# A change to a kernel

A Trainium2 kernel in Tile for eight cores. Each change is traced through the code before it is run; then its result is given, and at the end why.

## The inputs

From the reference program:

~~~python
kernel_name = 'mk_adaln_d1_jaxref_r8_3c0ce7'
~~~

The reference program's inputs, by name, type and shape, before any split over the cores:

~~~text
L0_attn_hidden_states: bfloat16 [1, 2048, 256]
L0_attn_in_proj_w: bfloat16 [1024, 256]
L0_attn_conv_w: bfloat16 [512, 1, 4]
L0_attn_conv_b: bfloat16 [512]
L0_attn_x_proj_w: bfloat16 [160, 512]
L0_attn_dt_proj_w: bfloat16 [512, 128]
L0_attn_dt_proj_b: bfloat16 [512]
L0_attn_A_log: bfloat16 [512, 16]
L0_attn_D: bfloat16 [512]
L0_attn_out_proj_w: bfloat16 [256, 512]
L0_ffn_gate_w: bfloat16 [64, 256]
L0_ffn_gu_w: bfloat16 [64, 128, 256]
L0_ffn_dp_w: bfloat16 [64, 256, 64]
L0_ffn_sh_gate_w: bfloat16 [64, 256]
L0_ffn_sh_up_w: bfloat16 [64, 256]
L0_ffn_sh_down_w: bfloat16 [256, 64]
L0_ffn_sh_gate1_w: bfloat16 [1, 256]
L0_c: bfloat16 [1, 256]
L0_wmod: bfloat16 [256, 1536]
~~~

## The kernel

This version passes the check below. Lines that stand in the diff are not repeated here, as marked.

~~~python
import concourse.bass as bass
from concourse import mybir
from contextlib import ExitStack
F = mybir.ActivationFunctionType
A = mybir.AluOpType
AX = mybir.AxisListType
f32 = mybir.dt.float32
bf = mybir.dt.bfloat16
hf = mybir.dt.float16
# ... lines 10 to 19 stand in the diff
        "L0_ffn_gu_w": (X, None, None),
        "L0_ffn_dp_w": (X, None, None),
        "L0_attn_A_log": (X, None),
        "L0_attn_D": (X,),
    }
def kernel(tc, ins, outs):
    nc = tc.nc
    out = outs[0]
    v, s, g_, pe = nc.vector, nc.scalar, nc.gpsimd, nc.tensor
    x_in = ins["L0_attn_hidden_states"]
    pid = nc.partition_id()
    with ExitStack() as st:
        cst = st.enter_context(tc.sbuf_pool(name="cst", bufs=1))
        dram = st.enter_context(tc.tile_pool(name="dram", bufs=1, space=bass.MemoryType.DRAM))
        frx = ExitStack()
        fr = frx.enter_context(tc.sbuf_pool(name="fr", bufs=1))
        def T(shape, dt, name):
# ... lines 37 to 43 stand in the diff
        Bb = T([128, 8, 256], hf, "Bb")
        Cb = T([128, 8, 256], hf, "Cb")
# ... lines 46 to 52 stand in the diff
        xh = FT([4, 256], bf, "xh")
        nc.sync.dma_start(out=xh[:], in_=x_in[0, bass.ds((pid * 256 + 2044) % 2048, 4), :])
        c_t = FT([128, 2], bf, "c_t")
        nc.scalar.dma_start(out=c_t[:], in_=ins["L0_c"][:, :].rearrange("o (k p) -> p (o k)", p=128))
        wmod = FT([128, 2, 1536], bf, "wmod")
        wmv = ins["L0_wmod"][:, :].rearrange("(k p) m -> p k m", p=128)
        nc.scalar.dma_start(out=wmod[:, :, 0:512], in_=wmv[:, :, 0:512])
        ipw = FT([128, 2, 4, 256], bf, "ipw")
        nc.sync.dma_start(out=ipw[:], in_=ins["L0_attn_in_proj_w"][:, :].rearrange("(t p m) h -> p t m h", t=2, m=4))
        xw = ins["L0_attn_x_proj_w"]
        xpw = FT([128, 512], bf, "xpw")
        nc.sync.dma_start(out=xpw[:], in_=xw[0:128, :])
        xpb = FT([32, 512], bf, "xpb")
        nc.sync.dma_start(out=xpb[:], in_=xw[128:160, :])
        dpw = FT([128, 4, 128], bf, "dpw")
        nc.sync.dma_start(out=dpw[:], in_=ins["L0_attn_dt_proj_w"][:, :].rearrange("(p m) r -> p m r", m=4))
        nc.sync.dma_start(out=wmod[:, :, 512:1536], in_=wmv[:, :, 512:1536])
        gun = FT([128, 4, 2, 256], bf, "gun")
        guv = ins["L0_ffn_gu_w"][:, :, :].rearrange("(p e) (t i) h -> t e i p h", e=2, t=2)
        for t in range(2):
            for e in range(2):
                nc.sync.dma_start(out=gun[64 * e:64 * e + 64, :, t, :], in_=guv[t, e])
        dpn = FT([128, 2, 8, 64], bf, "dpn")
        for m in range(2):
            nc.sync.dma_start(out=dpn[:, m], in_=ins["L0_ffn_dp_w"][:, 128 * m:128 * m + 128, :].rearrange("e p i -> p e i"))
        opw = FT([128, 2, 512], bf, "opw")
        nc.sync.dma_start(out=opw[:], in_=ins["L0_attn_out_proj_w"][:, :].rearrange("(m p) c -> p m c", p=128))
        xb = T([128, 3, 256], bf, "xb")
        xv = x_in[0, :, :].rearrange("(c r j) f -> r j c f", c=4, r=8)
        for h in range(2):
            nc.sync.dma_start(out=xb[64 * h:64 * h + 64, 0:1, :], in_=xv[bass.ds(pid, 1), :, h:h + 1, :].squeeze(0))
            nc.sync.dma_start(out=xb[64 * h:64 * h + 64, 1:3, :], in_=xv[bass.ds(pid, 1), :, 2:4, :].squeeze(0))
        idf = T([128, 128], f32, "idf")
        g_.memset(idf[:], 0.0)
        mhalf = T([128, 4], f32, "mhalf")
        g_.memset(mhalf[:], -0.5)
# ... lines 89 to 109 stand in the diff
        s.activation(dum[:], mhalf[:, 0:1], F.Silu)
        idb = T([128, 128], bf, "idb")
# ... lines 112 to 117 stand in the diff
            sm = sems.pop(0)
            inc = cc.remote_dma_broadcast_einops(dst, src, remote_sem=sm, **kw)
            cc.wait_inc(sm, inc, acquire=[dst])
        PAT = "R (S a) b c -> S (a b) R c"
        AG = "R p f -> S p R f"
        fps = ExitStack()
        pp = fps.enter_context(tc.psum_pool(name="ps0", bufs=1))
        ppt = fps.enter_context(tc.psum_pool(name="pst", bufs=2))
        ppf = fps.enter_context(tc.psum_pool(name="psf", bufs=4))
        def trans(srcs, idn=idb):
            p = ppt.tile([128, 1024], bf, name="ptr")
            o = 0
            for a, M, K in srcs:
                pe.transpose(p[0:M, o:o + K], a, idn[0:K, 0:K])
                o += K
            return p
# ... lines 134 to 141 stand in the diff
        v.bn_stats(st6[0:4, 2, :], xh[:])
# ... lines 143 to 165 stand in the diff
            pm = pp.tile([128, 8, 3], f32, name="pm")
            for m in range(lo, hi):
# ... lines 168 to 200 stand in the diff
        for h in range(2):
            p = fp()
            for mm in range(2):
                m = 2 * h + mm
                for k in range(2):
                    pe.matmul(p[:, 256 * mm:256 * mm + 256], ipT[:, 1, k, 128 * m:128 * m + 128], hT[:, k, 4:260], start=(k == 0), stop=(k == 1))
# ... lines 207 to 236 stand in the diff
            pe.matmul(px[:, 0:256], xpT[:, k, :], us[:, k, :], start=(k == 0), stop=(k == 3))
        dtr = FT([128, 256], hf, "dtr")
        v.tensor_copy(dtr[:], px[:, 0:256])
        pbc = fp()
        Bl = FT([128, 256], hf, "Bl")
        Cl = FT([128, 256], hf, "Cl")
        for q in range(2):
            for k in range(4):
                pe.matmul(pbc[:, 256 * q:256 * q + 256], xbT[:, k, 128 * q:128 * q + 128], us[:, k, :], start=(k == 0), stop=(k == 3))
        for h in range(2):
            p = fp()
            for mm in range(2):
                m = 2 * h + mm
                pe.matmul(p[:, 256 * mm:256 * mm + 256], dtbv[:, m, :], on1b[:], start=True, stop=False)
                pe.matmul(p[:, 256 * mm:256 * mm + 256], dtT[:, 128 * m:128 * m + 128], dtr[:], start=False, stop=True)
            s.activation(dt[:, 2 * h:2 * h + 2, :].rearrange("p m t -> p (m t)"), p[:], F.Softplus)
        v.tensor_scalar(Bl[:], pbc[:, 0:256], 1.0 / 32.0, None, A.mult)
        xch(Bb[:], Bl[:], repeat=AG)
        xch(dt_r[:], dt[:], rearrange=PAT)
# ... lines 256 to 276 stand in the diff
        mn = FT([128, 16], f32, "mn")
        v.tensor_reduce(mn[:], idf[:].rearrange("p (d n) -> p n d", n=16), axis=AX.X, op=A.add)
        stk = T([128, 64], f32, "stk")
        v.tensor_tensor(stk[:], idf[:, 0:64], idf[:, 64:128], A.add)
        alh = FT([64, 16], hf, "alh")
        v.tensor_copy(alh[:], al[:])
        pA = pp.tile([128, 8, 16], f32, name="pm")
        for g in range(8):
            pe.matmul(pA[:, g, :], sel[:, 128 * g:128 * g + 128], alh[:], start=True, stop=True)
        am = FT([128, 8, 16], f32, "am")
        v.tensor_tensor(am[:], pA[:], mn[:].unsqueeze(1).broadcast_to([128, 8, 16]), A.mult)
        alc = FT([128, 8], f32, "alc")
        v.tensor_reduce(alc[:], am[:], axis=AX.X, op=A.add)
        ae = FT([128, 8], f32, "ae")
        s.activation(ae[:], alc[:], F.Exp)
        Acol = T([128, 8], f32, "Acol")
        v.tensor_scalar(Acol[:], ae[:], -1.0, None, A.mult)
        dDf = FT([64, 1], f32, "dDf")
# ... lines 295 to 300 stand in the diff
        gab = []
        for i, q in enumerate((2, 5)):
            t1 = FT([128, 2], f32, "gt1%d" % i)
            t2 = FT([128, 2], f32, "gt2%d" % i)
            gg = T([128, 2], f32, "gg%d" % i)
            v.scalar_tensor_tensor(t1[:], mod[:, q, :], -1.0, mod[:, q, :], A.mult, A.max)
            v.tensor_scalar(t2[:], mod[:, q, :], 0.0, 2.0, A.is_ge, A.mult)
            v.tensor_scalar(t1[:], t1[:], 0.25, None, A.max)
            v.scalar_tensor_tensor(gg[:], t2[:], -1.0, t1[:], A.add, A.mult)
            gab.append(gg)
        ga, gb = gab
# ... lines 312 to 322 stand in the diff
        woT = T([64, 8, 256], bf, "woT")
        for h in range(2):
            p = trans([(og[:, m, 64 * R:64 * R + 64], 64, 128) for R in range(4 * h, 4 * h + 4) for m in range(2)])
            (s.copy if h else v.tensor_copy)(woT[:, 4 * h:4 * h + 4, :].rearrange("p r h -> p (r h)"), p[0:64, :])
        gwT = T([128, 2, 65], f32, "gwT")
        shT = T([128, 2, 128], bf, "shT")
        p = ppt.tile([128, 1024], bf, name="ptr")
        for k in range(2):
            pe.transpose(p[:, 66 * k:66 * k + 65], gwn[:, 128 * k:128 * k + 128], idb[0:65, 0:65])
            pe.transpose(p[:, 256 + 128 * k:384 + 128 * k], shn[:, 128 * k:128 * k + 128], idb[:])
        for k in range(2):
            s.copy(gwT[:, k, :], p[:, 66 * k:66 * k + 65])
        s.copy(shT[:].rearrange("p k m -> p (k m)"), p[:, 256:512])
        sdg = FT([128, 2, 64], bf, "sdg")
        for m in range(2):
            v.tensor_scalar(sdg[:, m, :], sdn[:, m, :], gb[:, m:m + 1], None, A.mult)
        sdT = T([64, 256], bf, "sdT")
        p = trans([(sdg[:, m, :], 64, 128) for m in range(2)])
        s.copy(sdT[:], p[0:64, 0:256])
        fps.close()
        Bf = Bb[:].rearrange("p r t -> p (r t)")
        Cf = Cb[:].rearrange("p r t -> p (r t)")
        dtf = dt_r[:].rearrange("p r t -> p (r t)")
        usf = us_r[:].rearrange("p r t -> p (r t)")
        sgf = sg_r[:].rearrange("p r t -> p (r t)")
        frx.close()
        sx = ExitStack()
        sp = st.enter_context(tc.sbuf_pool(name="sc", bufs=3))
        ap_ = st.enter_context(tc.sbuf_pool(name="ap", bufs=LA + 1))
        bp = st.enter_context(tc.sbuf_pool(name="bp", bufs=4))
        hp = st.enter_context(tc.sbuf_pool(name="hp", bufs=10))
        dtep = st.enter_context(tc.sbuf_pool(name="dtep", bufs=2))
        mo = st.enter_context(tc.sbuf_pool(name="mo", bufs=1))
        mo2 = st.enter_context(tc.sbuf_pool(name="mo2", bufs=2))
        ppm = st.enter_context(tc.psum_pool(name="psm", bufs=1))
        ppg = st.enter_context(tc.psum_pool(name="psg", bufs=3))
        ppd = st.enter_context(tc.psum_pool(name="psd", bufs=2))
# ... lines 360 to 368 stand in the diff
            dte[c] = t
        def exp_u(i):
            c, g = divmod(i, 8)
            pd = ppd.tile([128, CH], f32, name="pd")
            pe.matmul(pd[:], sel[:, 128 * g:128 * g + 128], dtf[:, c * CH:(c + 1) * CH], start=True, stop=True)
            aq[i] = ap_.tile([128, CH], f32, name="a")
            s.activation(aq[i][:], pd[:], F.Exp, scale=Acol[:, g:g + 1])
        def b_u(i):
            c, g = divmod(i, 8)
            bq[i] = bp.tile([128, CH], hf, name="b")
            g_.tensor_tensor(bq[i][:], dte[c][:, g, :], Bf[:, c * CH:(c + 1) * CH], A.mult)
        def sc_u(i):
            c, g = divmod(i, 8)
            t0, t1 = c * CH, (c + 1) * CH
            if g == 0:
                py[c] = ppy.tile([64, CH], f32, name="py")
# ... lines 385 to 397 stand in the diff
            for R in range(8):
                for h in range(2):
# ... lines 400 to 409 stand in the diff
            g_.tensor_tensor(r[:], ve[:], mhalf[:, 0:1], A.pow)
            yield
            xn2 = mo.tile([128, 256], f32, name="xn2")
            v.tensor_scalar(xn2[:], x1[:], m2[:, 0:1], r[:], A.subtract, A.mult)
            pt = ppm.tile([128, 2, 128], f32, name="po")
            for k in range(2):
                pe.transpose(pt[:, k, :], xn2[:, 128 * k:128 * k + 128], idf[:])
            h2f = mo.tile([128, 2, 128], f32, name="h2f")
            h2 = mo2.tile([128, 2, 128], hf, name="h2")
            for k in range(2):
                s.activation(h2f[:, k, :], pt[:, k, :], F.Identity, bias=mod[:, 3, k:k + 1], scale=cb1[:, k:k + 1])
            g_.tensor_copy(h2[:], h2f[:])
            yield
            pl = ppm.tile([128, 65], f32, name="po")
            for k in range(2):
# ... lines 425 to 434 stand in the diff
            s.activation(th[:], pl[:, 64:65], F.Tanh, scale=0.5)
            ex = mo.tile([128, 64], f32, name="ex")
            s.activation(ex[:], pl[:, 0:64], F.Exp, bias=nm[:])
            yield
# ... lines 439 to 449 stand in the diff
            else:
                for h in range(2):
                    hs = slice(64 * h, 64 * h + 64)
                    v.tensor_scalar(W2[hs, :, 0:4, :], em[hs, 32 * h:32 * h + 32].rearrange("t (r p e) -> t p r e", p=4, e=2), ri[hs, :], wsc, A.mult, A.mult)
            yield
            nq = 8 if big else 4
            def gu(q, t):
                pg = ppg.tile([128, 512], f32, name="pg")
                p_, r0_ = (q // 2, 4 * (q % 2)) if big else (q, 0)
# ... lines 459 to 468 stand in the diff
                pe.matmul(psh[:], h2[:, k, :], shT[:, k, :], start=(k == 0), stop=(k == 1))
            S = mo2.tile([128, 8, 512], hf, name="S")
            ssh = mo.tile([128, 64], hf, name="ssh")
            if silu:
                s.activation(ssh[:], psh[:, 0:64], F.Silu)
            else:
                s.activation(ssh[:], psh[:, 0:64], F.Tanh, scale=0.5)
            ush = mo.tile([128, 64], hf, name="ush")
            s.copy(ush[:], psh[:, 64:128])
            if not silu:
                gsh = mo.tile([128, 64], hf, name="gsh")
                v.scalar_tensor_tensor(gsh[:], ssh[:], 1.0, psh[:, 0:64], A.add, A.mult)
                ssh = gsh
            tsh = mo.tile([128, 64], bf, name="tsh")
            if silu:
                for q in range(nq):
# ... lines 485 to 491 stand in the diff
            tshT = mo.tile([64, 128], bf, name="tshT")
            s.copy(tshT[:], pst[:])
            pout = ppm.tile([128, 256], f32, name="pout")
            pe.matmul(pout[0:128 if big else 64, :], tshT[:, 0:128 if big else 64], sdT[:], start=True, stop=False)
            yield
            pend = []
            def down(q, tT):
# ... lines 499 to 508 stand in the diff
                v.tensor_tensor(t2[:], sw[:], u16[:], A.mult)
                pt2 = ppg.tile([128, 4, 128], bf, name="pg")
# ... lines 511 to 517 stand in the diff
                if q < nq:
                    if silu:
                        sq = S[:, q, :]
                    else:
                        pg = gu(q, 0)
                        tq = mo2.tile([128, 512], hf, name="tq")
                        s.activation(tq[:], pg[:], F.Tanh, scale=0.5)
                        s_ = mo2.tile([128, 512], hf, name="s_")
                        v.scalar_tensor_tensor(s_[:], tq[:], 1.0, pg[:], A.add, A.mult)
                        sq = s_[:]
                    pu = gu(q, 1)
                    u16 = mo2.tile([128, 512], hf, name="u16")
                    s.copy(u16[:], pu[:])
                    Wq = (W2[:, q // 2, 4 * (q % 2):4 * (q % 2) + 4, :] if big else W2[:, q, 0:4, :]).rearrange("p r e -> p (r e)")
                    sw = mo2.tile([128, 512], hf, name="sw")
                    g_.tensor_tensor(sw[:].rearrange("p (e i) -> p e i", i=64), sq.rearrange("p (e i) -> p e i", i=64),
                                     Wq.unsqueeze(2).broadcast_to([128, 8, 64]), A.mult)
                nd = None
                if m_ is not None:
                    nd = (m_[0], mid(*m_))
                if d_ is not None:
                    down(*d_)
                d_ = nd
                m_ = (q, sw, u16) if q < nq else None
                yield
            ob = mo2.tile([128, 256], bf, name="ob")
            if big:
                v.tensor_tensor(ob[:], pout[:], x1[:], A.add)
                src = ob[:]
            else:
                of = mo.tile([128, 256], f32, name="of")
                v.scalar_tensor_tensor(of[:], x1[:], 0.5, pout[:], A.mult, A.add)
                pf = ppm.tile([64, 256], f32, name="po")
                pe.matmul(pf[:], stk[:], of[:], start=True, stop=True)
                v.tensor_copy(ob[0:64, :], pf[:])
                src = ob[0:64, :]
            xch(o_r[b][:], src, repeat=AG)
            if big:
                for h in range(2):
# ... lines 557 to 586 stand in the diff
~~~

## The check

Each version is built for the chip and then run in the instruction-level simulator with its race detector on. The run must end, and the outputs must be finite and agree with the reference within bounds. A version can fail by a data race, a semaphore race, a deadlock, NaN or inf, wrong values, a read of memory that it has not written, or a refusal by the build. The simulator fills memory that was never written with NaN and refuses most reads of bytes that still belong to an earlier tile. Tile gives a tile its slot at its first write; tiles of one tag take their slots in the order in which the code first writes them, while other ready work may be reordered; a deadlock over slots is found when the kernel is built. The race detector takes semaphore waits and drains, with what follows from them, as order. Queue order serves between TensorE's matmuls and transposes, except in the row-tile case below; on another engine it does not order a compute instruction's write after an earlier compute instruction's read, whatever the distance. It also counts as data races, when nothing orders them, two engines on one PSUM bank and 32-partition quadrant, reads included; two matmuls from different row tiles of one tiling mode into one bank and quadrant; and two Pool instructions in which different Q7 cores both read or both write the same 16 partitions, the cores being counted from each operand's start partition. A wait on an engine's compute instruction covers its earlier compute instructions. Most reads of SBUF or PSUM bytes last written under another tensor's name are refused, padding included.

## Change 1, to the kernel above

~~~diff
--- before.py
+++ after.py
@@ -10,10 +10,10 @@
 NCH = 4
 CH = 512
 YS = 1024.0
-LA = 7
-WX = {1: 0, 3: 1, 5: 2, 7: 3}
-PLAN = {18: [0], 19: [0], 20: [0], 21: [0, 0], 22: [0], 23: [0], 24: [0], 25: [0], 26: [0, 1], 27: [0, 1], 28: [0, 1], 29: [0, 1], 30: [0], 31: [0]}
-TAIL = [0, 0, 0, 0, 0, 0, 1, 1, 1, 2, 1, 2, 1, 2, 1, 2]
+LA = 8
+PLAN = {18.5: [0], 19: [0], 19.5: [0], 20: [0], 20.5: [0], 21: [0], 22: [0], 22.5: [0], 23: [0], 23.5: [0], 24: [0], 24.5: [0],
+        25: [0], 25.5: [0], 26: [0], 26.5: [0], 27: [0], 27.5: [0], 28: [0], 29: [0], 30: [0], 30.5: [1], 31: [0], 31.5: [1], 32: [0, 1], 32.5: [1]}
+TAIL = [0, 0, 0, 0, 0, 0] + [1] * 12 + [2, 1] * 6
 def input_shard_spec():
     X = ("core_a", "core_b", "hbm")
     return {
@@ -37,7 +37,8 @@
             return cst.tile(shape, dt, name=name)
         def FT(shape, dt, name):
             return fr.tile(shape, dt, name=name)
-        wall = [T([128, 8, 768], bf, "wall%d" % p) for p in range(4)]
+        wgu = [T([128, 8, 2, 512], bf, "wgu%d" % p) for p in range(2)]
+        wdn = T([128, 8, 4, 256], bf, "wdn")
         dt_r = T([64, 8, 256], hf, "dt_r")
         us_r = T([64, 8, 256], hf, "us_r")
         sg_r = T([64, 8, 256], hf, "sg_r")
@@ -46,7 +47,7 @@
         y_r = [T([64, 8, 64], hf, "y_r%d" % c) for c in range(NCH)]
         NB = [128, 64, 64]
         o_r = [dram.tile([NB[b], 8, 256], bf, name="o_r%d" % b) for b in range(3)]
-        sh_outs = [w[:] for w in wall] + [dt_r[:], us_r[:], sg_r[:], Bb[:], Cb[:]] + [y[:] for y in y_r] + [o[:] for o in o_r]
+        sh_outs = [w[:] for w in wgu] + [wdn[:], dt_r[:], us_r[:], sg_r[:], Bb[:], Cb[:]] + [y[:] for y in y_r] + [o[:] for o in o_r]
         st.enter_context(tc.manual_schedule())
         xt = FT([128, 2, 256], bf, "xt")
         nc.sync.dma_start(out=xt[:], in_=x_in[0, bass.ds(pid * 256, 256), :].rearrange("(i p) h -> p i h", p=128))
@@ -89,21 +90,6 @@
         g_.affine_select(out=idf[:], in_=idf[:], compare_op=A.not_equal, fill=1.0, base=0, pattern=[[-1, 128]], channel_multiplier=1)
         cw = FT([128, 4, 4], bf, "cw")
         g_.dma_start(out=cw[:], in_=ins["L0_attn_conv_w"][:, 0, :].rearrange("(p m) k -> p m k", m=4))
-        cbr = FT([1, 512], bf, "cbr")
-        g_.dma_start(out=cbr[:], in_=ins["L0_attn_conv_b"][:].unsqueeze(0))
-        dtbr = FT([1, 512], bf, "dtbr")
-        g_.dma_start(out=dtbr[:], in_=ins["L0_attn_dt_proj_b"][:].unsqueeze(0))
-        msk = T([128, 8], f32, "msk")
-        g_.memset(msk[:, 0:1], 0.0)
-        g_.memset(msk[:, 1:8], 1.0)
-        mv = FT([128, 3, 2], f32, "mv")
-        g_.memset(mv[:], 1.0)
-        on1 = T([64, 1024], hf, "on1")
-        g_.memset(on1[:], 1.0)
-        on1b = FT([1, 256], bf, "on1b")
-        g_.memset(on1b[:], 1.0)
-        zr = T([128, 120], bf, "zr")
-        g_.memset(zr[:], 0.0)
         wz = FT([128, 512], bf, "wz")
         v.memset(wz[:], 0.0)
         dum = FT([128, 1], f32, "dum")
@@ -112,6 +98,26 @@
         v.tensor_copy(idb[:], idf[:])
         idh = T([128, 128], hf, "idh")
         v.tensor_copy(idh[:], idf[:])
+        cbr = FT([1, 512], bf, "cbr")
+        g_.dma_start(out=cbr[:], in_=ins["L0_attn_conv_b"][:].unsqueeze(0))
+        dtbr = FT([1, 512], bf, "dtbr")
+        g_.dma_start(out=dtbr[:], in_=ins["L0_attn_dt_proj_b"][:].unsqueeze(0))
+        selbc = FT([32, 256], bf, "selbc")
+        g_.tensor_copy(selbc[:].rearrange("k (q d n) -> k q d n", q=2, d=8),
+                       idb[0:32, 0:32].rearrange("k (q n) -> k q n", q=2).unsqueeze(2).broadcast_to([32, 2, 8, 16]))
+        msk = T([128, 8], f32, "msk")
+        g_.memset(msk[:, 0:1], 0.0)
+        g_.memset(msk[:, 1:8], 1.0)
+        mv = FT([128, 3, 2], f32, "mv")
+        g_.memset(mv[:], 1.0)
+        on1 = T([64, 1], hf, "on1")
+        g_.memset(on1[:], 1.0)
+        on1b = FT([1, 256], bf, "on1b")
+        g_.memset(on1b[:], 1.0)
+        zr = T([128, 120], bf, "zr")
+        g_.memset(zr[:], 0.0)
+        al = FT([64, 16], bf, "al")
+        g_.dma_start(out=al[:], in_=ins["L0_attn_A_log"][:, :])
         cc = st.enter_context(tc.collective(replica_groups=[list(range(8))], shared_outs=sh_outs, sems=16))
         sems = list(cc.sems)
         def xch(dst, src, **kw):
@@ -134,8 +140,10 @@
         def fp():
             return ppf.tile([128, 512], f32, name="pf")
         pw0 = fp()
-        for i in range(8):
-            pe.matmul(pw0[:], wz[:, 0:128], wz[:], start=True, stop=True)
+        def warm(n):
+            for i in range(n):
+                pe.matmul(pw0[:], wz[:, 0:128], wz[:], start=True, stop=True)
+        warm(16)
         st6 = FT([128, 3, 6], f32, "st6")
         for i in range(2):
             v.bn_stats(st6[:, i, :], xt[:, i, :])
@@ -143,23 +151,36 @@
         for i in range(2):
             v.bn_aggr(mv[:, i, :], st6[:, i, :])
         v.bn_aggr(mv[0:4, 2, :], st6[0:4, 2, :])
-        ve = FT([128, 3], f32, "ve")
-        v.tensor_scalar(ve[:], mv[:, :, 1], 1e-5, None, A.add)
-        rs = FT([128, 3], f32, "rs")
-        g_.tensor_tensor(rs[:], ve[:], mhalf[:, 0:3], A.pow)
-        cdg = FT([128, 4, 4, 128], bf, "cdg")
-        g_.affine_select(out=cdg[:].rearrange("p m k c -> p (m k) c"), in_=cw[:].rearrange("p m k -> p (m k)").unsqueeze(2).broadcast_to([128, 16, 128]),
-                         compare_op=A.is_equal, fill=0.0, base=0, pattern=[[0, 16], [-1, 128]], channel_multiplier=1)
         scf = FT([128, 2], f32, "scf")
         s.activation(scf[:], c_t[:], F.Silu)
         sc3 = FT([128, 2, 3], bf, "sc3")
         r1 = FT([128, 2], f32, "r1")
         r2 = FT([128, 2], f32, "r2")
+        ve = FT([128, 3], f32, "ve")
         v.tensor_copy(sc3[:, :, 0], scf[:])
+        v.tensor_scalar(ve[:], mv[:, :, 1], 1e-5, None, A.add)
+        rs = FT([128, 3], f32, "rs")
+        g_.tensor_tensor(rs[:], ve[:], mhalf[:, 0:3], A.pow)
         v.tensor_tensor(r1[:], scf[:], sc3[:, :, 0], A.subtract)
         v.tensor_copy(sc3[:, :, 1], r1[:])
         v.tensor_tensor(r2[:], r1[:], sc3[:, :, 1], A.subtract)
         v.tensor_copy(sc3[:, :, 2], r2[:])
+        cdg = FT([128, 4, 4, 128], bf, "cdg")
+        g_.affine_select(out=cdg[:].rearrange("p m k c -> p (m k) c"), in_=cw[:].rearrange("p m k -> p (m k)").unsqueeze(2).broadcast_to([128, 16, 128]),
+                         compare_op=A.is_equal, fill=0.0, base=0, pattern=[[0, 16], [-1, 128]], channel_multiplier=1)
+        sel = T([64, 1024], hf, "sel")
+        g_.affine_select(out=sel[:].rearrange("k (m n) -> k m n", n=16), in_=on1[:].unsqueeze(2).broadcast_to([64, 64, 16]),
+                         compare_op=A.is_equal, fill=0.0, base=0, pattern=[[-1, 64], [0, 16]], channel_multiplier=1)
+        dD = FT([64, 1], bf, "dD")
+        g_.dma_start(out=dD[:], in_=ins["L0_attn_D"][:].unsqueeze(1))
+        gwn = FT([65, 256], bf, "gwn")
+        g_.dma_start(out=gwn[0:64, :], in_=ins["L0_ffn_gate_w"][:, :])
+        g_.dma_start(out=gwn[64:65, :], in_=ins["L0_ffn_sh_gate1_w"][:, :])
+        shn = FT([128, 256], bf, "shn")
+        g_.dma_start(out=shn[0:64, :], in_=ins["L0_ffn_sh_gate_w"][:, :])
+        g_.dma_start(out=shn[64:128, :], in_=ins["L0_ffn_sh_up_w"][:, :])
+        sdn = FT([128, 2, 64], bf, "sdn")
+        g_.dma_start(out=sdn[:], in_=ins["L0_ffn_sh_down_w"][:, :].rearrange("(m p) i -> p m i", p=128))
         mod = T([128, 6, 2], f32, "mod")
         modf = mod[:].rearrange("p a b -> p (a b)")
         def mods(lo, hi):
@@ -168,33 +189,59 @@
                 for k in range(2):
                     pe.matmul(pm[:, m - lo, :], wmod[:, k, 128 * m:128 * m + 128], sc3[:, k, :], start=(k == 0), stop=(k == 1))
             v.tensor_reduce(modf[:, lo:hi], pm[:, 0:hi - lo, :], axis=AX.X, op=A.add)
+        ipT = FT([128, 2, 2, 512], bf, "ipT")
+        pi = [trans([(ipw[:, t, m, 128 * k:128 * k + 128], 128, 128) for k in range(2) for m in range(4)]) for t in range(2)]
+        s.copy(ipT[:, 0].rearrange("p k m -> p (k m)"), pi[0][:])
+        xn = FT([128, 2, 256], hf, "xn")
+        xnh = FT([4, 256], hf, "xnh")
+        for i in range(2):
+            v.tensor_scalar(xn[:, i, :], xt[:, i, :], mv[:, i, 0:1], rs[:, i:i + 1], A.subtract, A.mult)
         mods(0, 4)
         ca1 = FT([128, 2], f32, "ca1")
         v.tensor_scalar(ca1[:], mod[:, 1, :], 1.0, None, A.add)
-        ipT = FT([128, 2, 2, 512], bf, "ipT")
-        pi = [trans([(ipw[:, t, m, 128 * k:128 * k + 128], 128, 128) for k in range(2) for m in range(4)]) for t in range(2)]
-        xn = FT([128, 2, 256], hf, "xn")
-        xnh = FT([4, 256], hf, "xnh")
         v.tensor_scalar(xnh[:], xh[:], mv[0:4, 2, 0:1], rs[0:4, 2:3], A.subtract, A.mult)
-        for i in range(2):
-            v.tensor_scalar(xn[:, i, :], xt[:, i, :], mv[:, i, 0:1], rs[:, i:i + 1], A.subtract, A.mult)
-        s.copy(ipT[:, 1].rearrange("p k m -> p (k m)"), pi[1][:])
-        v.tensor_copy(ipT[:, 0].rearrange("p k m -> p (k m)"), pi[0][:])
-        pT = pp.tile([128, 2, 260], hf, name="pT")
+        pT = pp.tile([128, 2, 264], hf, name="pT")
         hT = FT([128, 2, 260], hf, "hT")
         for k in range(2):
-            pe.transpose(pT[:, k, 0:4], xnh[:, 128 * k:128 * k + 128], idh[0:4, 0:4])
             for i in range(2):
                 pe.transpose(pT[:, k, 4 + 128 * i:132 + 128 * i], xn[:, i, 128 * k:128 * k + 128], idh[:])
-        v.tensor_scalar(hT[:, 0, :], pT[:, 0, :], ca1[:, 0:1], mod[:, 0, 0:1], A.mult, A.add)
-        s.activation(hT[:, 1, :], pT[:, 1, :], F.Identity, bias=mod[:, 0, 1:2], scale=ca1[:, 1:2])
-        v.tensor_scalar(hT[:, :, 0:4], hT[:, :, 0:4], msk[:, bass.ds(pid, 1)], None, A.mult)
+        for k in range(2):
+            pe.transpose(pT[:, k, 260:264], xnh[:, 128 * k:128 * k + 128], idh[0:4, 0:4])
+        for k in range(2):
+            v.tensor_scalar(hT[:, k, 4:260], pT[:, k, 4:260], ca1[:, k:k + 1], mod[:, 0, k:k + 1], A.mult, A.add)
+        hh = FT([128, 2, 4], f32, "hh")
+        for k in range(2):
+            v.tensor_scalar(hh[:, k, :], pT[:, k, 260:264], ca1[:, k:k + 1], mod[:, 0, k:k + 1], A.mult, A.add)
+        v.tensor_scalar(hT[:, :, 0:4], hh[:], msk[:, bass.ds(pid, 1)], None, A.mult)
+        s.copy(ipT[:, 1].rearrange("p k m -> p (k m)"), pi[1][:])
+        xpv = xpw[:].rearrange("r (p m) -> r m p", m=4)
+        xbv = xpb[:].rearrange("r (p m) -> r m p", m=4)
+        xpT = FT([128, 4, 128], bf, "xpT")
+        xbT = FT([128, 4, 256], bf, "xbT")
+        dtT = FT([128, 512], bf, "dtT")
+        px_ = trans([(xpv[:, m, :], 128, 128) for m in range(4)] + [(dpw[:, m, :], 128, 128) for m in range(4)])
+        warm(10)
+        pbs = []
+        for h in range(2):
+            pb = fp()
+            for m in (2 * h, 2 * h + 1):
+                pe.matmul(pb[:, 256 * (m % 2):256 * (m % 2) + 256], xbv[:, m, :], selbc[:], start=True, stop=True)
+            v.tensor_copy(xbT[:, 2 * h:2 * h + 2, :].rearrange("p a b -> p (a b)"), pb[:])
         uu = FT([128, 4, 260], hf, "uu")
         for m in range(4):
             p = fp()
             for k in range(2):
-                pe.matmul(p[:, 0:259], ipT[:, 0, k, 128 * m:128 * m + 128], hT[:, k, 1:260], start=(k == 0), stop=(k == 1))
-            (s.copy if m % 2 else v.tensor_copy)(uu[:, m, 0:259], p[:, 0:259])
+                pe.matmul(p[:, 0:256], ipT[:, 0, k, 128 * m:128 * m + 128], hT[:, k, 4:260], start=(k == 0), stop=(k == 1))
+            for k in range(2):
+                pe.matmul(p[:, 256:260], ipT[:, 0, k, 128 * m:128 * m + 128], hT[:, k, 0:4], start=(k == 0), stop=(k == 1))
+            if m % 2:
+                s.copy(uu[:, m, 4:260], p[:, 0:256])
+                s.copy(uu[:, m, 0:4], p[:, 256:260])
+            else:
+                v.tensor_copy(uu[:, m, 4:260], p[:, 0:256])
+                v.tensor_copy(uu[:, m, 0:4], p[:, 256:260])
+        v.tensor_copy(xpT[:].rearrange("p a b -> p (a b)"), px_[:, 0:512])
+        v.tensor_copy(dtT[:], px_[:, 512:1024])
         us = FT([128, 4, 256], hf, "us")
         sg = FT([128, 4, 256], hf, "sg")
         dt = FT([128, 4, 256], hf, "dt")
@@ -207,30 +254,14 @@
             s.activation(sg[:, 2 * h:2 * h + 2, :].rearrange("p m t -> p (m t)"), p[:], F.Silu)
         cbv = cbr[:].rearrange("o (p m) -> o m p", m=4)
         dtbv = dtbr[:].rearrange("o (p m) -> o m p", m=4)
-        selbc = FT([32, 256], bf, "selbc")
-        g_.tensor_copy(selbc[:].rearrange("k (q d n) -> k q d n", q=2, d=8),
-                       idb[0:32, 0:32].rearrange("k (q n) -> k q n", q=2).unsqueeze(2).broadcast_to([32, 2, 8, 16]))
-        xpv = xpw[:].rearrange("r (p m) -> r m p", m=4)
-        xbv = xpb[:].rearrange("r (p m) -> r m p", m=4)
-        xpT = FT([128, 4, 128], bf, "xpT")
-        xbT = FT([128, 4, 256], bf, "xbT")
-        dtT = FT([128, 512], bf, "dtT")
-        p = trans([(xpv[:, m, :], 128, 128) for m in range(4)] + [(dpw[:, m, :], 128, 128) for m in range(4)])
-        v.tensor_copy(xpT[:].rearrange("p a b -> p (a b)"), p[:, 0:512])
-        v.tensor_copy(dtT[:], p[:, 512:1024])
         for h in range(2):
             p = fp()
             for mm in range(2):
                 m = 2 * h + mm
                 pe.matmul(p[:, 256 * mm:256 * mm + 256], cbv[:, m, :], on1b[:], start=True, stop=False)
                 for k in range(4):
-                    pe.matmul(p[:, 256 * mm:256 * mm + 256], cdg[:, m, k, :], uu[:, m, k:k + 256], start=False, stop=(k == 3))
+                    pe.matmul(p[:, 256 * mm:256 * mm + 256], cdg[:, m, k, :], uu[:, m, k + 1:k + 257], start=False, stop=(k == 3))
             s.activation(us[:, 2 * h:2 * h + 2, :].rearrange("p m t -> p (m t)"), p[:], F.Silu)
-        for h in range(2):
-            pb = fp()
-            for m in (2 * h, 2 * h + 1):
-                pe.matmul(pb[:, 256 * (m % 2):256 * (m % 2) + 256], xbv[:, m, :], selbc[:], start=True, stop=True)
-            v.tensor_copy(xbT[:, 2 * h:2 * h + 2, :].rearrange("p a b -> p (a b)"), pb[:])
         xch(us_r[:], us[:], rearrange=PAT)
         px = fp()
         for k in range(4):
@@ -256,21 +287,6 @@
         v.tensor_scalar(Cl[:], pbc[:, 256:512], 1.0 / 32.0, None, A.mult)
         xch(Cb[:], Cl[:], repeat=AG)
         xch(sg_r[:], sg[:], rearrange=PAT)
-        al = FT([64, 16], bf, "al")
-        g_.dma_start(out=al[:], in_=ins["L0_attn_A_log"][:, :])
-        dD = FT([64, 1], bf, "dD")
-        g_.dma_start(out=dD[:], in_=ins["L0_attn_D"][:].unsqueeze(1))
-        gwn = FT([65, 256], bf, "gwn")
-        g_.dma_start(out=gwn[0:64, :], in_=ins["L0_ffn_gate_w"][:, :])
-        g_.dma_start(out=gwn[64:65, :], in_=ins["L0_ffn_sh_gate1_w"][:, :])
-        shn = FT([128, 256], bf, "shn")
-        g_.dma_start(out=shn[0:64, :], in_=ins["L0_ffn_sh_gate_w"][:, :])
-        g_.dma_start(out=shn[64:128, :], in_=ins["L0_ffn_sh_up_w"][:, :])
-        sdn = FT([128, 2, 64], bf, "sdn")
-        g_.dma_start(out=sdn[:], in_=ins["L0_ffn_sh_down_w"][:, :].rearrange("(m p) i -> p m i", p=128))
-        sel = T([64, 1024], hf, "sel")
-        g_.affine_select(out=sel[:].rearrange("k (m n) -> k m n", n=16), in_=on1[:].rearrange("k (m n) -> k m n", n=16),
-                         compare_op=A.is_equal, fill=0.0, base=0, pattern=[[-1, 64], [0, 16]], channel_multiplier=1)
         r0 = FT([128, 8], f32, "r0")
         v.tensor_reduce(r0[:], idf[:].rearrange("p (d n) -> p d n", n=16), axis=AX.X, op=A.add)
         v.tensor_copy(zr[:, 56:64], r0[:])
@@ -295,6 +311,10 @@
         v.tensor_copy(dDf[:], dD[:])
         dgD = T([64, 64], bf, "dgD")
         v.tensor_scalar(dgD[:], idb[0:64, 0:64], dDf[:], 1.0 / YS, A.mult, A.mult)
+        ogu = [T([128, 2, 512], bf, "ogu%d" % h) for h in range(2)]
+        for h in range(2):
+            p = trans([(gun[:, 2 * h + p_, t, 128 * k:128 * k + 128], 128, 128) for p_ in range(2) for t in range(2) for k in range(2)])
+            (s.copy if h else v.tensor_copy)(ogu[h][:].rearrange("p a b -> p (a b)"), p[:])
         mods(4, 12)
         cb1 = T([128, 2], f32, "cb1")
         v.tensor_scalar(cb1[:], mod[:, 4, :], 1.0, None, A.add)
@@ -312,11 +332,9 @@
         dpg = FT([128, 2, 512], bf, "dpg")
         for m in range(2):
             v.tensor_scalar(dpg[:, m, :], dpn[:, m].rearrange("p e i -> p (e i)"), gb[:, m:m + 1], None, A.mult)
-        own = [T([128, 768], bf, "own%d" % p) for p in range(4)]
-        for p_ in range(4):
-            p = trans([(gun[:, p_, t, 128 * k:128 * k + 128], 128, 128) for t in range(2) for k in range(2)]
-                      + [(dpg[:, m, 128 * p_:128 * p_ + 128], 128, 128) for m in range(2)])
-            (s.copy if p_ % 2 else v.tensor_copy)(own[p_][:], p[:, 0:768])
+        odn = T([128, 4, 256], bf, "odn")
+        p = trans([(dpg[:, m, 128 * p_:128 * p_ + 128], 128, 128) for p_ in range(4) for m in range(2)])
+        s.copy(odn[:].rearrange("p a b -> p (a b)"), p[:])
         og = FT([128, 2, 512], bf, "og")
         for m in range(2):
             v.tensor_scalar(og[:, m, :], opw[:, m, :], ga[:, m:m + 1], None, A.mult)
@@ -360,9 +378,10 @@
         ppy = st.enter_context(tc.psum_pool(name="psy", bufs=1))
         dtu_r = cst.tile([64, 2048], hf, name="dtu_r")
         dte, aq, bq, hq, py = {}, {}, {}, {}, {}
+        def mul_dtu(t0, t1):
+            v.tensor_tensor(dtu_r[:, t0:t1], dtf[:, t0:t1], usf[:, t0:t1], A.mult)
         def load_dte(c):
             t0 = c * CH
-            v.tensor_tensor(dtu_r[:, t0:t0 + CH], dtf[:, t0:t0 + CH], usf[:, t0:t0 + CH], A.mult)
             t = dtep.tile([128, 8, CH], hf, name="dte")
             for g in range(8):
                 nc.sync.dma_start(out=t[:, g, :], in_=dtu_r[8 * g:8 * g + 8, t0:t0 + CH].unsqueeze(1).broadcast_to([8, 16, CH]))
@@ -385,13 +404,16 @@
                 pe.matmul(py[c][:], dgD[:], usf[:, t0:t1], start=True, stop=False)
             hq[i] = hp.tile([128, CH], hf, name="h")
             v.tensor_tensor_scan(hq[i][:], aq.pop(i)[:], bq.pop(i)[:], 0.0 if c == 0 else hq[i - 8][:, CH - 1:CH], A.mult, A.add)
+        def c_u(i):
+            c, g = divmod(i, 8)
+            t0, t1 = c * CH, (c + 1) * CH
             hc = sp.tile([128, CH], hf, name="hc")
             v.tensor_tensor(hc[:], hq[i][:], Cf[:, t0:t1], A.mult)
             pe.matmul(py[c][:], zr[:, 56 - 8 * g:120 - 8 * g], hc[:], start=False, stop=(g == 7))
-            if g == 7:
-                yg = mo2.tile([64, CH], hf, name="yg")
-                v.tensor_tensor(yg[:], py[c][:], sgf[:, t0:t1], A.mult)
-                xch(y_r[c][:], yg[:], rearrange="R p (S j) -> S p R j")
+        def y_u(c):
+            yg = mo2.tile([64, CH], hf, name="yg")
+            v.tensor_tensor(yg[:], py[c][:], sgf[:, c * CH:(c + 1) * CH], A.mult)
+            xch(y_r[c][:], yg[:], rearrange="R p (S j) -> S p R j")
         def back(b, silu):
             big = b == 0
             po = ppm.tile([128, 256], f32, name="po")
@@ -400,10 +422,13 @@
                     pe.matmul(po[64 * h:64 * h + 64, :], y_r[h if big else b + 1][:, R, :], woT[:, R, :], start=(R == 0), stop=(R == 7))
             x1 = mo2.tile([128, 256], f32, name="x1")
             v.scalar_tensor_tensor(x1[:], po[:], YS, xb[:, b, :], A.mult, A.add)
+            yield
             s6 = mo.tile([128, 6], f32, name="s6")
             v.bn_stats(s6[:], x1[:])
+            yield
             m2 = mo.tile([128, 2], f32, name="m2")
             v.bn_aggr(m2[:], s6[:])
+            yield
             ve = mo.tile([128, 1], f32, name="ve2")
             v.tensor_scalar(ve[:], m2[:, 1:2], 1e-5, None, A.add)
             r = mo.tile([128, 1], f32, name="r2_")
@@ -425,10 +450,12 @@
                 pe.matmul(pl[:], h2f[:, k, :], gwT[:, k, :], start=(k == 0), stop=(k == 1))
             m8 = mo.tile([128, 8], f32, name="m8")
             v.max(m8[:], pl[:, 0:64])
+            yield
             nm = mo.tile([128, 1], f32, name="nm")
             v.tensor_scalar(nm[:], m8[:, 0:1], -1.0, None, A.mult)
             rp = mo.tile([128, 64], f32, name="rp")
             v.match_replace(rp[:], m8[:], pl[:, 0:64], -3.0e38)
+            yield
             mk = mo.tile([128, 64], f32, name="mk")
             v.tensor_tensor(mk[:], rp[:], pl[:, 0:64], A.not_equal)
             th = mo.tile([128, 1], f32, name="th")
@@ -439,11 +466,13 @@
             em = mo.tile([128, 64], f32, name="em")
             sm = mo.tile([128, 1], f32, name="sm")
             v.scalar_tensor_tensor(em[:], ex[:], 1.0, mk[:], A.mult, A.mult, accum_out=sm[:])
+            yield
             ri = mo.tile([128, 1], f32, name="ri")
             v.reciprocal(ri[:], sm[:])
             wsc = 1.0 if silu else 0.5
             sgt = mo2.tile([128, 1], f32, name="sgt")
             v.tensor_scalar(sgt[:], th[:], 1.0, 0.5 * wsc, A.add, A.mult)
+            yield
             W2 = mo2.tile([128, 4, 8, 2], hf, name="W2")
             if big:
                 v.tensor_scalar(W2[:], em[:].rearrange("t (r p e) -> t p r e", p=4, e=2), ri[:], wsc, A.mult, A.mult)
@@ -459,10 +488,10 @@
                 for k in range(2):
                     o = 256 * t + 128 * k
                     if big:
-                        pe.matmul(pg[:], h2[:, k, :], wall[p_][:, r0_:r0_ + 4, o:o + 128], start=(k == 0), stop=(k == 1))
+                        pe.matmul(pg[:], h2[:, k, :], wgu[p_ // 2][:, r0_:r0_ + 4, p_ % 2, o:o + 128], start=(k == 0), stop=(k == 1))
                     else:
                         for h in range(2):
-                            pe.matmul(pg[64 * h:64 * h + 64, :], h2[:, k, 64 * h:64 * h + 64], wall[p_][:, 4 * h:4 * h + 4, o:o + 128], start=(k == 0), stop=(k == 1))
+                            pe.matmul(pg[64 * h:64 * h + 64, :], h2[:, k, 64 * h:64 * h + 64], wgu[p_ // 2][:, 4 * h:4 * h + 4, p_ % 2, o:o + 128], start=(k == 0), stop=(k == 1))
                 return pg
             psh = ppm.tile([128, 128], f32, name="po")
             for k in range(2):
@@ -485,7 +514,7 @@
                     pg = gu(q, 0)
                     s.activation(S[:, q, :], pg[:], F.Silu)
                     if q % 2:
-                        yield
+                        yield "silu"
             v.scalar_tensor_tensor(tsh[:], ush[:], sgt[:], ssh[:], A.mult, A.mult)
             pst = ppm.tile([64, 128], bf, name="po")
             pe.transpose(pst[:], tsh[:], idb[:])
@@ -499,10 +528,10 @@
                 p_, r0_ = (q // 2, 4 * (q % 2)) if big else (q, 0)
                 for r_ in range(4):
                     if big:
-                        pe.matmul(pout[:], tT[:, r_, :], wall[p_][:, r0_ + r_, 512:768], start=False, stop=(q == nq - 1 and r_ == 3))
+                        pe.matmul(pout[:], tT[:, r_, :], wdn[:, r0_ + r_, p_, :], start=False, stop=(q == nq - 1 and r_ == 3))
                     else:
                         for h in range(2):
-                            pe.matmul(pout[64 * h:64 * h + 64, :], tT[:, r_, 64 * h:64 * h + 64], wall[p_][:, 4 * h + r_, 512:768],
+                            pe.matmul(pout[64 * h:64 * h + 64, :], tT[:, r_, 64 * h:64 * h + 64], wdn[:, 4 * h + r_, p_, :],
                                       start=(h == 1 and q == 0 and r_ == 0), stop=(q == nq - 1 and r_ == 3))
             def mid(q, sw, u16):
                 t2 = mo2.tile([128, 512], bf, name="t2")
@@ -511,7 +540,7 @@
                 for r_ in range(4):
                     pe.transpose(pt2[:, r_, :], t2[:, 128 * r_:128 * r_ + 128], idb[:])
                 tT = mo2.tile([128, 4, 128], bf, name="tT")
-                (v.tensor_copy if not silu or q % 4 == 3 else s.copy)(tT[:], pt2[:])
+                (v.tensor_copy if not silu or q % 2 else s.copy)(tT[:], pt2[:])
                 return tT
             m_, d_ = None, None
             for q in range(nq + 2):
@@ -557,30 +586,44 @@
                     nc.sync.dma_start(out=out[0, 512 * h:512 * h + 512, :].rearrange("(r j) f -> j r f", r=8), in_=o_r[b][64 * h:64 * h + 64])
             else:
                 nc.sync.dma_start(out=out[0, 512 + 512 * b:1024 + 512 * b, :].rearrange("(r j) f -> j r f", r=8), in_=o_r[b][:])
+        mul_dtu(0, CH)
         load_dte(0)
+        mul_dtu(CH, 4 * CH)
+        load_dte(1)
         ne = nb = 0
         gens = {}
-        for i in range(32):
-            while ne < min(32, i + LA):
+        hold = False
+        def step(b):
+            if b not in gens:
+                gens[b] = back(b, b == 0)
+            return next(gens[b], None) == "silu"
+        for i in range(33):
+            while ne < min(32, i + LA) and not hold:
                 exp_u(ne)
                 ne += 1
             while nb < min(32, i + 2):
                 b_u(nb)
                 nb += 1
-            sc_u(i)
-            if i in WX:
-                p_ = WX[i]
-                xch(wall[p_][:], own[p_][:], repeat=AG)
-            if i % 8 == 2 and i < 24:
+            if i < 32:
+                sc_u(i)
+            for b in PLAN.get(i, ()):
+                hold = step(b)
+            if i:
+                c_u(i - 1)
+                if i % 8 == 0:
+                    y_u(i // 8 - 1)
+            if i == 1:
+                xch(wgu[0][:].rearrange("p r a b -> p r (a b)"), ogu[0][:].rearrange("p a b -> p (a b)"), repeat=AG)
+            elif i == 3:
+                xch(wgu[1][:].rearrange("p r a b -> p r (a b)"), ogu[1][:].rearrange("p a b -> p (a b)"), repeat=AG)
+            elif i == 9:
+                xch(wdn[:].rearrange("p r a b -> p r (a b)"), odn[:].rearrange("p a b -> p (a b)"), repeat=AG)
+            if i in (8, 16):
                 load_dte(i // 8 + 1)
-            for b in PLAN.get(i, ()):
-                if b not in gens:
-                    gens[b] = back(b, b == 0)
-                next(gens[b], None)
+            for b in PLAN.get(i + 0.5, ()):
+                hold = step(b)
         for b in TAIL:
-            if b not in gens:
-                gens[b] = back(b, b == 0)
-            next(gens[b], None)
+            step(b)
         for b in range(3):
             for _ in gens[b]:
                 pass
~~~

### Trace

1. Hunks, in order.
 - LA 7→8, so pool `ap` has 9 slots. WX goes; PLAN gains half steps, TAIL is longer.
 - `wall`×4 becomes `wgu`×2 plus `wdn`; the shared list follows.
 - The Pool preamble moves; `selbc` and `al` come earlier; `on1` shrinks to [64,1].
 - `warm` replaces the loop of 8 matmuls.
 - `rs`, `cdg`, `sel` and the small loads move.
 - `pT` becomes 264 columns, halo at 260:264, with new `hh`; `uu` is now filled 260 wide, in two matmul groups; `px_` and `xbT` move up.
 - `own` becomes `ogu`×2 and `odn`.
 - `mul_dtu` is split out; `sc_u` is split into `sc_u`, `c_u`, `y_u`.
 - `back` gets more yields and new weight indices; the driver runs 33 trips with `hold`.

2. Space. `wgu` is 2·8·2·512·2 = 32768 B per partition and `wdn` 16384, together 49152, the same as four walls of 12288. `ogu` 4096 plus `odn` 2048 equals 4·1536. The extra `ap` slot costs 2048 and `on1` gives back about that. No growth of note.

3. Pool preamble. `selbc` reads `idb[0:32, 0:32]`, written by `v.tensor_copy(idb[:], idf[:])` above it. Both operands start at partition 0, so each Q7 core keeps its own partitions. `sel` reads `on1[:].unsqueeze(2).broadcast_to([64, 64, 16])`: source [64,1,1], all ones, so the mask is unchanged. `idh` is written before use. Closed.

4. Halo. Does `hT` keep its content? `pT[:, k, 4:260]` comes from the main transposes and 260:264 from `xnh`; columns 0:4 are neither written nor read. Byte offsets are 8, 264, 520 and, for k=1, 528 more: all multiples of 4 with even lengths, so the paired-slot rule for 2-byte transposes in the Trainium skill (PSUM — Partial Sum Buffer) places every element. The tile is 1056 B, within a bank. `hh` gets the same affine and is then masked into `hT[:, :, 0:4]`. All 260 columns are written before the matmuls over 4:260 and 0:4.

5. `uu`. The group on `p[:, 0:256]` has finished both k before `start` on 256:260 clears the bank's bits. Clearing touches bits, not data, so the finished sums stand. Before, `uu[j]` held `hT[j+1]`, read at k:k+256. Now `uu[j]` holds `hT[j]`, read at k+1:k+257; for k=3 that is 4:260. Same taps, inside the 260 written.

6. Slots of `ptr` (2): pi[0] and pi[1] fill both. `s.copy` of pi[0] and of pi[1] both precede `px_` in code, and its reads come before the next `trans`. Slots of `pf` (4): pw0 is last written by `warm(10)`, before the two pb tiles and the four uu tiles. The fourth following tile can reuse pw0. Closed.

7. Weights. `ogu[h]` orders p_, t, k: within p_%2 the column is 256t+128k, which `wgu[p_ // 2][:, r0_:r0_ + 4, p_ % 2, o:o + 128]` reads. `odn` orders p_, then m: 256 columns, read by `wdn[:, r, p_, :]`. Both replace the old 0:512 and 512:768 ranges. The `xch` calls come at i=1, 3 and 9. The total is 5 + 3 + 4 + 3 = 15, below 16 semaphores.

8. Scan pipeline. At i=0, exps 0..7 are issued; at i, up to i+7, with nine `a` slots. b runs to i+1 with four slots. `load_dte(2)` at i=8 needs dte[0], last read by b_u(7), issued at i=6. b_u(16) comes at i=15, after it. `load_dte(3)` at 16 needs dte[1], last read at i=14; b_u(24) comes at 23. `mul_dtu` covers 0:512 and 512:2048 ahead of their loads. `hq`: the scan reads i-8 and `c_u` i-1, with ten slots.

9. `hold`: can it starve `aq.pop(i)`? The generator `back(0)` yields at x1, bn_stats, bn_aggr, r, h2, max, match_replace, ex, em, sgt, W2 (11), then four "silu" yields as steps 12–15. Step 12 falls at key 24.5. At i=24, `ne` is already min(32, 24+8) = 32. Nothing is held back.

10. `py`, one slot in `psy`. At i=8 the code runs `sc_u(8)`, whose g=0 does `pe.matmul(py[c][:], dgD[:], ...)` for c=1. Only afterwards does it run `c_u(7)`, which adds into py[0], and `y_u(0)`, which reads it. Is that a deadlock? The first write of py[1] needs py[0]'s release, which depends on `c_u(7)` and `y_u(0)`. Those need hc(7) from hq[7] and `Cf`; none needs py[1]. The scan of i=8 does not read py either. With the stated rule that other ready work may be reordered, the py[1] matmul waits for its slot while the later code's matmul goes ahead on TensorE, and no cycle exists in the data. If `manual_schedule` were to pin TensorE to code order, the matmul on py[1] would stand in front of the one that frees py[0]: a cycle at build. The printed lines do not define that call. The spot recurs at i=16 and 24.

11. Correctness of values there: py[0] gets `start=True` from dgD, then eight adds, stop at g=7, then `y_u`. py[1] starts only with py[0] released, so no `start` clears a live sum.

12. `back` interleaving on `psm` tags `po` and `pout` (one slot each). `pl` now lives across steps 6 to 8. For b=0 these are keys 21, 22, 22.5, with no other generator alive. b=0 has 23 steps in PLAN plus 6 in TAIL, and ends at step 27. b=1 has keys 30.5, 31.5, 32, 32.5, four steps, none with `pl` live and none reaching `pout`. TAIL then gives b=1 steps 5..16, `pl` included, with no other generator running. b=1's `pout` is first written in step 12, after b=0 ends. In `[2, 1] * 6`, b=1 ends at step 19 in the third pair with its `pf`, when b=2 is at step 3 and holds no `po`. b=2 reaches `pl` in the sixth pair. No clash.

13. Data for `back`: b=0 starts at 18.5 after y_u(1) at 16; b=1 at 30.5 after y_u(2) at 24; b=2 in TAIL after y_u(3) at i=32, where `c_u(31)` precedes it. `x1` has two slots: b=0's is done before b=2's.

14. Copy engines: `(v.tensor_copy if not silu or q % 2 else s.copy)` reads a PSUM tile of its own bank; legal on both.

15. Weighing. Values, indices, banks and semaphores close. The riskiest access is the first write of py[1] before py[0] is finished in code order. It closes by the slot rule together with the freedom to reorder ready work, since `c_u(7)` and `y_u(0)` depend on nothing of chunk 1. The forecast is a pass, with a slot deadlock at build as the main alternative.

Verdict before the run: it passes the check (chance of passing: 57 in 100).

### Result

The version deadlocked.

~~~text
concourse.bass_interp.DeadlockException: Deadlock detected!
Tile py_780 (needed by I-781, InstMatmult from kernel.py::404) is waiting for a slot of tag 'py' (without tag= or offset=, a tile's tag is its name) of pool 'psy' (bufs=1); all of that tag's slots are held by py_689.
Tile dte_896 (needed by I-897, InstDMACopy from kernel.py::387) is waiting for a slot of tag 'dte' (without tag= or offset=, a tile's tag is its name) of pool 'dtep' (bufs=2); all of that tag's slots are held by dte_644, dte_791.
If the tiles on a line above must be live at the same time, raise bufs= for their tag or give some of them another tag.
Core 0, ins I-786, InstMatmult from kernel.py::412 deadlocked waiting for instruction I-781, InstMatmult from kernel.py::404 to start in instruction I-786
Core 0, ins I-788, InstTensorTensor from kernel.py::415 deadlocked waiting for instruction I-786, InstMatmult from kernel.py::412 to complete in instruction I-788
Core 0, ins I-789, InstRemoteDMABroadcastHostgenTriggerAnt from kernel.py::125 deadlocked waiting for instruction I-788, InstTensorTensor from kernel.py::415 to complete in instruction I-789
Core 0, ins I-790, InstRemoteWaitInc from kernel.py::126 deadlocked waiting for instruction I-789, InstRemoteDMABroadcastHostgenTriggerAnt from kernel.py::125 to complete in instruction I-790
Core 0, ins I-801, InstMatmult from kernel.py::392 deadlocked waiting for instruction I-786, InstMatmult from kernel.py::412 to start in instruction I-801
Core 0, ins I-803, InstActivation from kernel.py::394 deadlocked waiting for instruction I-801, InstMatmult from kernel.py::392 to complete in instruction I-803
Core 0, ins I-805, InstTensorTensor from kernel.py::398 deadlocked waiting for instruction I-790, InstRemoteWaitInc from kernel.py::126 to start in instruction I-805
Core 0, ins I-807, InstTensorScalarPtr from kernel.py::406 deadlocked waiting for instruction I-788, InstTensorTensor from kernel.py::415 to start in instruction I-807
[cut]
~~~

## Trying a fix

Step 10 names this cycle: I-781 (line 404) starts py[1] in `sc_u(8)` and waits for py_689; I-786 (line 412, `c_u(7)`) queues behind it, and I-788 (line 415, `y_u(0)`) behind that. dte_896 likely starves downstream; the message is cut. The start belongs in `c_u`.

~~~diff
--- before.py
+++ after.py
@@ -400,7 +400,4 @@
             c, g = divmod(i, 8)
             t0, t1 = c * CH, (c + 1) * CH
-            if g == 0:
-                py[c] = ppy.tile([64, CH], f32, name="py")
-                pe.matmul(py[c][:], dgD[:], usf[:, t0:t1], start=True, stop=False)
             hq[i] = hp.tile([128, CH], hf, name="h")
             v.tensor_tensor_scan(hq[i][:], aq.pop(i)[:], bq.pop(i)[:], 0.0 if c == 0 else hq[i - 8][:, CH - 1:CH], A.mult, A.add)
@@ -408,4 +405,7 @@
             c, g = divmod(i, 8)
             t0, t1 = c * CH, (c + 1) * CH
+            if g == 0:
+                py[c] = ppy.tile([64, CH], f32, name="py")
+                pe.matmul(py[c][:], dgD[:], usf[:, t0:t1], start=True, stop=False)
             hc = sp.tile([128, CH], hf, name="hc")
             v.tensor_tensor(hc[:], hq[i][:], Cf[:, t0:t1], A.mult)
~~~

`c_u(8)` runs at i=9, after `c_u(7)` and `y_u(0)` at i=8, so every py start now follows the last read of its predecessor; i=16 and i=24 close likewise. No tile or bank is added, and each group still starts with dgD before its eight adds. The dte wait should vanish, since `b_u(15)` precedes `load_dte(3)`. A race or wrong value in the rearranged stages, hidden by the deadlock, is the remaining risk. Chance of passing: 87 in 100.

The patched version passed the check.

The run confirms that the cycle over `py` is gone and that the `dte` wait went with it; the patched version was not run on a chip. The patch cures the fault and adds no order beyond the one slot's own. It gives up the early issue of the `dgD` matmul, now one trip later, beside `c_u`. The one-trip lag between scan and `c_u` stays. The printed lines show no other place to mend.

## Why change 1 failed

The rule that decides is that TensorE keeps code order here, so a matmul waiting for its slot holds up the later one that would free it. The message shows this; that it comes from `tc.manual_schedule()` is likely. The kernel before the change was safe because its single `sc_u` ran the last add and the read at `g == 7` before the next `g == 0`.

On a chip. The build stops while the instructions are being ordered, so no program exists and nothing reaches a chip.

The trace in hindsight. Step 10 found the exact place and named the cycle, then closed it with "the py[1] matmul waits for its slot while the later code's matmul goes ahead on TensorE". It took the freedom to reorder ready work to hold under `st.enter_context(tc.manual_schedule())`. The name of that call warns that code order may be kept; step 10 raised this and set it aside. Step 15 then rested the forecast on the same assumption.

Step 8's order for `dte` is right in itself, and the patched version passes without any change to it.

Steps 9 and 12 hold on a recount. `back(0)` yields eleven times before the "silu" ones, and PLAN gives b=0 its twelfth step at 24.5, after `ne` has reached 32. The keys of PLAN that hold a 0 number 23.

To carry over. When a software-pipelining edit under `tc.manual_schedule()` splits a loop body, look at each tile that has to reuse a slot, whatever the tag's `bufs`. Neither a use of the old tile that has to finish before the slot is free, nor anything such a use waits for, may stand behind the new tile's first write in the code order of that write's engine.
